# Small scratch operations added on VectorE and GpSimd around the layernorm statistics and the V staging of a quaternion-attention plus MoE kernel

A Trainium2 kernel in raw Bass, reviewed for correctness before it was run.

## The reference

~~~python
import numpy as np
import jax
import jax.numpy as jnp
def _softmax(x, axis=-1):
    return jax.nn.softmax(x, axis=axis)
def _gelu(x):
    return jax.nn.gelu(x, approximate=True)
def _silu(x):
    return jax.nn.silu(x)
def _sigmoid(x):
    return jax.nn.sigmoid(x)
def _layernorm(x, axis=-1, eps=1e-05):
    m = jnp.mean(x, axis=axis, keepdims=True)
    v = jnp.var(x, axis=axis, keepdims=True)
    return (x - m) / jnp.sqrt(v + eps)
def _scatter_add(tgt, idx, src, axis=0):
    return tgt.at[idx].add(src)
def _segment_sum(src, seg, n):
    return jax.ops.segment_sum(src, seg, n)
kernel_name = 'mk_seq_postln_d1_jaxref_r4_94e149'
def setup_inputs(seed: int=0):
    np.random.seed(seed)
    _w = jnp.asarray
    def _L0_attn_setup():
        import jax, jax.numpy as jnp
        import numpy as np
        EMBED_DIM = 256
        NUM_HEADS = 16
        def quat_norm(q, eps=1e-06):
            r, i, j, k = jnp.split(q, 4, axis=-1)
            n = jnp.sqrt(r * r + i * i + j * j + k * k + eps)
            return jnp.concatenate([r / n, i / n, j / n, k / n], axis=-1)
        def quat_linear(x, W, b):
            B, T, D = x.shape
            D4 = D // 4
            xs = x.reshape(B, T, 4, D4)
            A = jnp.einsum('btcd,wdo->btcwo', xs, W) + b
            r = A[:, :, 0, 0] - A[:, :, 1, 1] - A[:, :, 2, 2] - A[:, :, 3, 3]
            i = A[:, :, 1, 0] + A[:, :, 0, 1] + A[:, :, 3, 2] - A[:, :, 2, 3]
            j = A[:, :, 2, 0] - A[:, :, 3, 1] + A[:, :, 0, 2] + A[:, :, 1, 3]
            k = A[:, :, 3, 0] + A[:, :, 2, 1] - A[:, :, 1, 2] + A[:, :, 0, 3]
            return jnp.concatenate([r, i, j, k], axis=-1)
        key = jax.random.key(seed)
        ks = jax.random.split(key, 10)
        B, T, D = (2, 512, EMBED_DIM)
        D4 = D // 4
        s = 0.02
        x = jax.random.normal(ks[0], (B, T, D), dtype=jnp.float32)
        def proj(kw, kb):
            W = jax.random.normal(kw, (4, D4, D4), dtype=jnp.float32) * s
            b = jax.random.normal(kb, (4, D4), dtype=jnp.float32) * s
            return (W, b)
        qW, qb = proj(ks[1], ks[2])
        kW, kb = proj(ks[3], ks[4])
        vW, vb = proj(ks[5], ks[6])
        oW, ob = proj(ks[7], ks[8])
        J = jax.random.normal(ks[9], (D,), dtype=jnp.float32) * 0.01
        return {'x': x, 'qW': qW, 'qb': qb, 'kW': kW, 'kb': kb, 'vW': vW, 'vb': vb, 'oW': oW, 'ob': ob, 'J': J}
    _L0_attn_in = _L0_attn_setup()
    def _L0_ffn_setup():
        import jax, jax.numpy as jnp
        import numpy as np
        E = 16
        G = 4
        EPG = E // G
        K = 4
        TOPK_GROUP = 2
        PER_GROUP_K = K // TOPK_GROUP
        def _route(xf, router_w, correction_bias):
            S = xf.shape[0]
            logits = xf @ router_w.T
            scores = jax.nn.sigmoid(logits)
            sb = scores + correction_bias
            grp_top = jax.lax.top_k(sb.reshape(S, G, EPG), PER_GROUP_K)[0]
            group_scores = grp_top.sum(axis=-1)
            _, group_idx = jax.lax.top_k(group_scores, TOPK_GROUP)
            group_mask = jnp.zeros((S, G), sb.dtype).at[jnp.arange(S)[:, None], group_idx].set(1.0)
            score_mask = jnp.broadcast_to(group_mask[:, :, None], (S, G, EPG)).reshape(S, E)
            masked = jnp.where(score_mask > 0, sb, -jnp.inf)
            _, topk_idx = jax.lax.top_k(masked, K)
            w = jnp.take_along_axis(scores, topk_idx, axis=1)
            w = w / (w.sum(axis=-1, keepdims=True) + 1e-20)
            return (topk_idx, w, scores)
        key = jax.random.key(seed)
        ks = jax.random.split(key, 9)
        B, T, C, H, HS = (2, 256, 256, 64, 512)
        std = 0.02
        return {'x': jax.random.normal(ks[0], (B, T, C), jnp.float32), 'router_w': jax.random.normal(ks[1], (E, C), jnp.float32) * std, 'correction_bias': jnp.zeros((E,), jnp.float32), 'gate_w': jax.random.normal(ks[2], (E, C, H), jnp.float32) * std, 'up_w': jax.random.normal(ks[3], (E, C, H), jnp.float32) * std, 'down_w': jax.random.normal(ks[4], (E, H, C), jnp.float32) * std, 'shared_gate_w': jax.random.normal(ks[5], (HS, C), jnp.float32) * std, 'shared_up_w': jax.random.normal(ks[6], (HS, C), jnp.float32) * std, 'shared_down_w': jax.random.normal(ks[7], (C, HS), jnp.float32) * std}
    _L0_ffn_in = _L0_ffn_setup()
    _d = {'L0_attn_x': _L0_attn_in['x'], 'L0_attn_qW': _L0_attn_in['qW'], 'L0_attn_qb': _L0_attn_in['qb'], 'L0_attn_kW': _L0_attn_in['kW'], 'L0_attn_kb': _L0_attn_in['kb'], 'L0_attn_vW': _L0_attn_in['vW'], 'L0_attn_vb': _L0_attn_in['vb'], 'L0_attn_oW': _L0_attn_in['oW'], 'L0_attn_ob': _L0_attn_in['ob'], 'L0_attn_J': _L0_attn_in['J'], 'L0_ffn_router_w': _L0_ffn_in['router_w'], 'L0_ffn_correction_bias': _L0_ffn_in['correction_bias'], 'L0_ffn_gate_w': _L0_ffn_in['gate_w'], 'L0_ffn_up_w': _L0_ffn_in['up_w'], 'L0_ffn_down_w': _L0_ffn_in['down_w'], 'L0_ffn_shared_gate_w': _L0_ffn_in['shared_gate_w'], 'L0_ffn_shared_up_w': _L0_ffn_in['shared_up_w'], 'L0_ffn_shared_down_w': _L0_ffn_in['shared_down_w']}
    _x0 = _d['L0_attn_x']
    _d['L0_attn_x'] = jax.random.normal(jax.random.fold_in(jax.random.key(seed), 1), (16, 1024, 256), dtype=_x0.dtype)
    del _x0
    return _d
def reference(L0_attn_x, L0_attn_qW, L0_attn_qb, L0_attn_kW, L0_attn_kb, L0_attn_vW, L0_attn_vb, L0_attn_oW, L0_attn_ob, L0_attn_J, L0_ffn_router_w, L0_ffn_correction_bias, L0_ffn_gate_w, L0_ffn_up_w, L0_ffn_down_w, L0_ffn_shared_gate_w, L0_ffn_shared_up_w, L0_ffn_shared_down_w):
    def _L0_attn_ref(x, qW, qb, kW, kb, vW, vb, oW, ob, J):
        import jax, jax.numpy as jnp
        import numpy as np
        EMBED_DIM = 256
        NUM_HEADS = 16
        def quat_norm(q, eps=1e-06):
            r, i, j, k = jnp.split(q, 4, axis=-1)
            n = jnp.sqrt(r * r + i * i + j * j + k * k + eps)
            return jnp.concatenate([r / n, i / n, j / n, k / n], axis=-1)
        def quat_linear(x, W, b):
            B, T, D = x.shape
            D4 = D // 4
            xs = x.reshape(B, T, 4, D4)
            A = jnp.einsum('btcd,wdo->btcwo', xs, W) + b
            r = A[:, :, 0, 0] - A[:, :, 1, 1] - A[:, :, 2, 2] - A[:, :, 3, 3]
            i = A[:, :, 1, 0] + A[:, :, 0, 1] + A[:, :, 3, 2] - A[:, :, 2, 3]
            j = A[:, :, 2, 0] - A[:, :, 3, 1] + A[:, :, 0, 2] + A[:, :, 1, 3]
            k = A[:, :, 3, 0] + A[:, :, 2, 1] - A[:, :, 1, 2] + A[:, :, 0, 3]
            return jnp.concatenate([r, i, j, k], axis=-1)
        B, T, D = x.shape
        H = NUM_HEADS
        Dh = D // H
        scale = Dh ** (-0.5)
        q = quat_norm(quat_linear(x, qW, qb))
        k = quat_norm(quat_linear(x, kW, kb))
        v = quat_linear(x, vW, vb)
        q_ = q.reshape(B, T, H, Dh)
        k_ = k.reshape(B, T, H, Dh)
        v_ = v.reshape(B, T, H, Dh)
        scores = jnp.einsum('bthd,bshd->bhts', q_, k_) * scale
        scores = scores + jnp.mean(jnp.sin(J[:T])) * 0.1
        attn = jax.nn.softmax(scores, axis=-1)
        out = jnp.einsum('bhts,bshd->bthd', attn, v_).reshape(B, T, D)
        return quat_linear(out, oW, ob)
    def _L0_ffn_ref(x, router_w, correction_bias, gate_w, up_w, down_w, shared_gate_w, shared_up_w, shared_down_w):
        import jax, jax.numpy as jnp
        import numpy as np
        E = 16
        G = 4
        EPG = E // G
        K = 4
        TOPK_GROUP = 2
        PER_GROUP_K = K // TOPK_GROUP
        def _route(xf, router_w, correction_bias):
            S = xf.shape[0]
            logits = xf @ router_w.T
            scores = jax.nn.sigmoid(logits)
            sb = scores + correction_bias
            grp_top = jax.lax.top_k(sb.reshape(S, G, EPG), PER_GROUP_K)[0]
            group_scores = grp_top.sum(axis=-1)
            _, group_idx = jax.lax.top_k(group_scores, TOPK_GROUP)
            group_mask = jnp.zeros((S, G), sb.dtype).at[jnp.arange(S)[:, None], group_idx].set(1.0)
            score_mask = jnp.broadcast_to(group_mask[:, :, None], (S, G, EPG)).reshape(S, E)
            masked = jnp.where(score_mask > 0, sb, -jnp.inf)
            _, topk_idx = jax.lax.top_k(masked, K)
            w = jnp.take_along_axis(scores, topk_idx, axis=1)
            w = w / (w.sum(axis=-1, keepdims=True) + 1e-20)
            return (topk_idx, w, scores)
        B, T, C = x.shape
        S = B * T
        xf = x.reshape(S, C)
        sg = xf @ shared_gate_w.T
        su = xf @ shared_up_w.T
        shared_out = jax.nn.silu(sg) * su @ shared_down_w.T
        topk_idx, w, _scores = _route(xf, router_w, correction_bias)
        combine = jnp.zeros((S, E), xf.dtype).at[jnp.arange(S)[:, None], topk_idx].add(w)
        g = jnp.einsum('sc,ech->esh', xf, gate_w)
        u = jnp.einsum('sc,ech->esh', xf, up_w)
        h = jax.nn.silu(g) * u
        hw = h * combine.T[:, :, None]
        routed = jnp.einsum('esh,ehc->sc', hw, down_w)
        return (shared_out + routed).reshape(B, T, C)
    x = L0_attn_x
    x = _layernorm(x + _L0_attn_ref(x, L0_attn_qW, L0_attn_qb, L0_attn_kW, L0_attn_kb, L0_attn_vW, L0_attn_vb, L0_attn_oW, L0_attn_ob, L0_attn_J), axis=-1)
    x = _layernorm(x + _L0_ffn_ref(x, L0_ffn_router_w, L0_ffn_correction_bias, L0_ffn_gate_w, L0_ffn_up_w, L0_ffn_down_w, L0_ffn_shared_gate_w, L0_ffn_shared_up_w, L0_ffn_shared_down_w), axis=-1)
    return x
_drawn_inputs = setup_inputs
def setup_inputs(seed=0):
    import zlib
    import numpy as np
    out = dict(_drawn_inputs(seed))
    spreads = {'L0_ffn_correction_bias': (0.0, 0.8)}
    factors = {'L0_attn_qW': 8.0,
     'L0_attn_qb': 27.069,
     'L0_attn_kW': 8.0,
     'L0_attn_kb': 59.987,
     'L0_attn_vW': 8.0,
     'L0_attn_vb': 4.179,
     'L0_attn_oW': 4.023,
     'L0_ffn_router_w': 8.0,
     'L0_ffn_gate_w': 8.0,
     'L0_ffn_up_w': 8.0,
     'L0_ffn_down_w': 8.0,
     'L0_attn_J': 64.0,
     'L0_ffn_shared_gate_w': 7.5,
     'L0_ffn_shared_up_w': 7.475,
     'L0_ffn_shared_down_w': 7.505}
    for name, (base, spread) in spreads.items():
        noise = np.random.default_rng([zlib.crc32(name.encode()), seed]).standard_normal(out[name].shape)
        drawn = base * np.exp(spread * noise) if base else spread * noise
        out[name] = jnp.asarray(drawn.astype(out[name].dtype))
    for name, factor in factors.items():
        out[name] = (out[name] * factor).astype(out[name].dtype)
    return out
~~~

## The kernel before

This version passed the check below.

Parts that the change does not touch are left out, as marked.

~~~python
from contextlib import ExitStack
import concourse.bass as bass
import numpy as np
from concourse import mybir
ALU = mybir.AluOpType
ACT = mybir.ActivationFunctionType
F32 = mybir.dt.float32
F16 = mybir.dt.float16
BF16 = mybir.dt.bfloat16
AX = mybir.AxisListType.X
P = 128
B, T, D = 16, 1024, 256
HEADS, DH, COMP = 16, 16, 64
NHG = 4
ST = T // P
QS = 256.0
SIGN = {(1, 0): -1.0, (2, 0): -1.0, (3, 0): -1.0, (2, 1): -1.0, (3, 2): -1.0, (1, 3): -1.0}
NTOK = B * T
TB = 512
NTB = NTOK // TB
SUB = TB // P
E, EH, HS = 16, 64, 512
CR, CS = E * EH // P, HS // P
CH = CR + CS
RSQRT = ("x", "half", "y0", "u1", "v1", "y1", "u2", "v2", "y2", "u3", "v3", "y3")
def rsqrt(dve, V, S, rnd, last, y, x, u, eps, scale):
# ... lines 27 to 29 left out
    S.wait(dve, rnd, last)
    step(V.tensor_scalar(u, x, eps, scale, ALU.add, ALU.mult))
    S.wait(dve, rnd, "x")
    step(V.tensor_scalar(y.bitcast(I32), u.bitcast(I32), 1, None, ALU.logical_shift_right))
    S.wait(dve, rnd, "half")
    step(V.tensor_scalar(y.bitcast(I32), y.bitcast(I32), -1.0, float(0x5f3759df), ALU.mult, ALU.add))
    for n in (1, 2, 3):
        S.wait(dve, rnd, f"y{n - 1}")
        step(V.tensor_tensor(x, y, y, ALU.mult))
        S.wait(dve, rnd, f"u{n}")
        step(V.scalar_tensor_tensor(out=x, in0=x, scalar=-0.5, in1=u, op0=ALU.mult, op1=ALU.mult))
        S.wait(dve, rnd, f"v{n}")
        step(V.scalar_tensor_tensor(out=y, in0=x, scalar=1.5, in1=y, op0=ALU.add, op1=ALU.mult))
class Steps:
    def __init__(self, sem, names):
        self.sem, self.at, self.n = sem, {s: i + 1 for i, s in enumerate(names)}, len(names)
    def wait(self, eng, rnd, step):
        eng.wait_ge(self.sem, rnd * self.n + self.at[step])
def small_math(eng, nc, sem):
    count = [0]
    def link(ins):
        ins.then_inc(sem, 1)
        count[0] += 1
        eng.wait_ge(sem, count[0])
    return link, count
def attention(nc, x, qW, qb, kW, kb, vW, vb, oW, ob, J, x1):
    xrows = x.rearrange("b t d -> (b t) d")
    with ExitStack() as ctx:
        def sb(name, shape, dt=F32):
            return ctx.enter_context(nc.sbuf_tensor(name, shape, dt))
        def sem(name):
            return ctx.enter_context(nc.semaphore(name))
        kst = sb("k_stat", [P, 2, HEADS // 2, 2, T], F16)
        qmv = sb("q_mov", [P, 2, HEADS // 2, T], F16)
        vall = sb("v_all", [P, 2, ST, D])
        vstat = sb("v_stat", [P, ST, 4, 2, DH])
        prob = sb("prob", [P, 8, T])
        osb = sb("osb", [P, T])
        rden = sb("rden", [P, 2, 16])
        ot = sb("ot", [P, T])
        ysb = sb("y", [P, 2, ST, D])
        xt = sb("x_tile", [P, 2, D])
        xT = sb("xT", [P, 2, P])
        qkb = sb("qkb", [P, 2, 4, COMP])
        qkn = sb("qkn", [P, 2, 4, COMP])
        n2 = sb("n2", [P, 2, COMP])
        rn = sb("rn", [P, 2, COMP])
        nu = sb("nu", [P, 2, COMP])
        parts = sb("parts", [P, 2, HEADS, 4, DH], F16)
        wqkv = sb("wqkv", [P, 2, 3, D])
        wo = sb("wo", [P, NHG, D])
        bqkv = sb("bqkv", [P, 3, D])
        bo = sb("bo", [P, D])
        id32 = sb("id32", [P, P])
        id16 = sb("id16", [P, P], F16)
        jt = sb("jt", [P, 4])
        st6 = sb("st6", [P, ST, 6])
        mv = sb("mv", [P, ST, 2])
        rstd = sb("rstd", [P, ST])
        ru = sb("ru", [P, ST])
        base = prob[:, 0:3, :].rearrange("p a b -> p (a b)")
        wbase = base[:, 0:768].rearrange("p (m w o) -> p m w o", m=3, w=4)
        wobase = base[:, 768:1024].rearrange("p (w o) -> p w o", w=4)
        bbase = base[:, 1024:2048].rearrange("p (m w o) -> p m w o", m=4, w=4)
        jrow = base[:, 2048:2304]
        jk = base[:, 2304:2560]
        psS = ctx.enter_context(nc.psum_tensor("psS", [P, 2, T], F32))
        psO = ctx.enter_context(nc.psum_tensor("psO", [P, 2, 512], F32))
        pr0 = ctx.enter_context(nc.psum_tensor("pr0", [P, 512], F32))
        pr1 = ctx.enter_context(nc.psum_tensor("pr1", [P, 512], F32))
        pr0h = pr0[:].bitcast(F16)
        pr1h = pr1[:].bitcast(F16)
        w_loaded = sem("w_loaded")
        pool_setup = sem("pool_setup")
        dve_setup = sem("dve_setup")
        act_setup = sem("act_setup")
        x_loaded = [sem(f"x_loaded{k}") for k in range(2)]
        y_loaded = sem("y_loaded")
        y_biased = sem("y_biased")
        x1_stored = sem("x1_stored")
        scores_done = sem("scores_done")
        exp_done = sem("exp_done")
        pv_done = sem("pv_done")
        v_staged = sem("v_staged")
        proj_done = sem("proj_done")
        proj_added = sem("proj_added")
        PE_PREP = Steps(sem("pe_prep"), ["xT", "qk", "v", "qT", "kT"])
        DV_PREP = Steps(sem("dve_prep"), ["xT", "qk", "v", "n2", *RSQRT, "norm", "qhi", "khi0", "khi1", "qlo",
                                          "klo0", "klo1", "qT", "kT0", "kT1"])
        PL_PREP = Steps(sem("pool_prep"), ["sq"])
        DV_LN = Steps(sem("dve_ln"), [f"stats{s}" for s in range(ST)] + [f"mean{s}" for s in range(ST)] + [*RSQRT]
                      + [f"out{s}" for s in range(ST)])
        DV_NORM = Steps(sem("dve_norm"), ["o0", "o1", "r0", "m0", "r1", "m1", "n0", "n1"])
        NW = 6 + 4 + 4 + 1
        block = ctx.enter_context(nc.Block())
        def each_iteration(eng, prologue, body, tail, batch_end=lambda b, par: None):
            def batch(b, par, edge):
                body(b * 4, 0, b, par, edge)
                with eng.Fori(1, NHG) as hg:
                    body(b * 4 + hg, hg, b, par, edge)
                batch_end(b, par)
            prologue()
            batch(0, 0, "first")
            with eng.Fori(0, (B - 2) // 2) as b2:
                for odd in range(2):
                    batch(b2 * 2 + 1 + odd, 1 - odd, "")
            batch(B - 1, 1, "last")
            tail()
        def is_first(hg):
            return isinstance(hg, int)
        OGROUPS = [(1, 0, [(0, 1)], 0), (2, 0, [(1, 0), (2, 1)], 1), (2, 1, [(3, 0)], 1), (4, 0, [(4, 1)], 3),
                   (5, 0, [(5, 1)], 4), (6, 0, [(6, 0), (7, 1)], 5)]
        NOG = len(OGROUPS)
        @block.sync
        def _(sp):
# ... lines 145 to 155 left out
                sp.dma_start(xt[:, k, :], xrows[bass.ds(u * P, P), :]).then_inc(x_loaded[k], 16)
            def prologue():
                for k in range(2):
                    load_x(0, k, k, False)
                with sp.Fori(1, 4) as r:
                    for k in range(2):
                        load_x(r, k, r * 2 + k, True)
            def body(g, hg, b, par, edge):
                if edge != "last":
                    for k in range(2):
                        load_x(g + 4, k, (g + 4) * 2 + k, True)
                if is_first(hg):
                    if edge != "first":
                        sp.wait_ge(x1_stored, b * 16)
                    sp.dma_start(ysb[:, par], token_tiles(xrows, b)).then_inc(y_loaded, 16)
            def token_tiles(rows, b):
                return rows[bass.ds(b * T, T), :].rearrange("(s p) d -> p s d", p=P)
            def store(b, par):
                DV_LN.wait(sp, b, f"out{ST - 1}")
                sp.dma_start(token_tiles(x1, b), ysb[:, par]).then_inc(x1_stored, 16)
            def batch_end(b, par):
                if isinstance(b, int) and b == 0:
                    sp.sem_inc(x1_stored, 16)
                else:
                    store(b - 1, 1 - par)
            def tail():
                store(B - 1, 1)
                sp.wait_ge(x1_stored, 16 * (B + 1))
            each_iteration(sp, prologue, body, tail, batch_end)
        @block.gpsimd
        def _(pool):
            link, _c = small_math(pool, nc, pool_setup)
            link(nc.gpsimd.memset(id32[:], 0.0))
            link(nc.gpsimd.affine_select(out=id32[:], in_=id32[:], compare_op=ALU.not_equal, fill=1.0, base=0,
                                         pattern=[[-1, P]], channel_multiplier=1))
            link(nc.gpsimd.tensor_copy(id16[:], id32[:]))
            for par in range(2):
                link(nc.gpsimd.memset(kst[64:128, par, :, 0, :].bitcast(F32), 0.0))
                link(nc.gpsimd.memset(kst[0:64, par, :, 1, :].bitcast(F32), 0.0))
            assert _c[0] == POOL_SETUP
            pool.wait_ge(dve_setup, DVE_SETUP)
            def prep(u):
                DV_PREP.wait(pool, u, "qk")
                nc.gpsimd.tensor_tensor(qkn[:], qkb[:], qkb[:], ALU.mult).then_inc(PL_PREP.sem, 1)
            def stage_v(g, hg, par, s, first):
                if not first:
                    pool.wait_ge(pv_done, (g - 1) * 2 * ST + 2 * s + 2)
                src = vall[:, par, s, bass.ds(hg * COMP, COMP)].rearrange("p (j d) -> p j d", j=4)
                nc.gpsimd.tensor_copy(vstat[:, s, :, 0, :], src).then_inc(v_staged, 1)
            def prologue():
                with pool.Fori(0, 4) as r:
                    for k in range(2):
                        prep(r * 2 + k)
            def body(g, hg, b, par, edge):
                if is_first(hg):
                    DV_PREP.wait(pool, b * ST + ST - 1, "v")
                for s in range(ST):
                    stage_v(g, hg, par, s, is_first(hg) and edge == "first")
                if edge != "last":
                    prep((g + 4) * 2)
                    prep((g + 4) * 2 + 1)
                if is_first(hg):
                    pool.wait_ge(y_loaded, b * 16 + 16)
                    for s in range(ST):
                        nc.gpsimd.tensor_tensor(ysb[:, par, s], ysb[:, par, s], bo[:], ALU.add).then_inc(y_biased, 1)
            each_iteration(pool, prologue, body, lambda: None)
        @block.scalar
        def _(act):
            act.wait_ge(dve_setup, J_REDUCED)
            nc.scalar.activation(jk, jrow, ACT.Sin).then_inc(act_setup, 1)
            act.wait_ge(dve_setup, J_SUMMED)
            nc.scalar.activation(jt[:, 1:2], jt[:, 0:1], ACT.Exp, scale=0.1 / D).then_inc(act_setup, 1)
            def body(g, hg, b, par, edge):
                for n in range(4 * ST):
                    act.wait_ge(scores_done, g * 32 + n + 1)
                    if n % 4 == 0 and not (is_first(hg) and edge == "first" and n < 8):
                        act.wait_ge(pv_done, g * 2 * ST + (n // 4) * 2 - 2)
                    nc.scalar.activation(prob[:, n % 8, :], psS[:, n % 2, :], ACT.Exp,
                                         scale=DH ** -0.5 / (QS * QS)).then_inc(exp_done, 1)
            each_iteration(act, lambda: None, body, lambda: None)
        @block.vector
        def _(dve):
            V = nc.vector
            link, c = small_math(dve, nc, dve_setup)
            dve.wait_ge(w_loaded, 16 * NW)
            TWO_PI, MAGIC = float(2 * np.pi), 12582912.0
            link(V.tensor_scalar(jk, jrow, 1.0 / TWO_PI, MAGIC, ALU.mult, ALU.add))
            link(V.tensor_scalar(jk, jk, MAGIC, None, ALU.subtract))
            link(V.scalar_tensor_tensor(out=jrow, in0=jk, scalar=-6.28125, in1=jrow, op0=ALU.mult, op1=ALU.add))
            link(V.scalar_tensor_tensor(out=jrow, in0=jk, scalar=-(TWO_PI - 6.28125), in1=jrow, op0=ALU.mult, op1=ALU.add))
            link(V.tensor_scalar(jrow, jrow, 3.1415925, -3.1415925, ALU.min, ALU.max))
            assert c[0] == J_REDUCED
            dve.wait_ge(act_setup, 1)
            link(V.tensor_reduce(jt[:, 0:1], jk, AX, ALU.add))
            assert c[0] == J_SUMMED
            dve.wait_ge(act_setup, 2)
            ec = jt[:, 1:2]
            for i in range(4):
                rows = slice(64 * (i % 2), 64 * (i % 2) + 64)
                for o in range(4):
                    sgn = SIGN.get((i, o), 1.0)
                    cols = slice(o * COMP, o * COMP + COMP)
                    link(V.tensor_scalar(wqkv[rows, i // 2, :, cols], wbase[rows, :, o ^ i, :], sgn, None, ALU.mult))
                    if i == 0 and o == 0:
                        link(V.memset(wo[:], 0.0))
                    for j in range(4):
                        r = slice(32 * j, 32 * j + DH)
                        link(V.tensor_scalar(wo[r, i, cols], wobase[r, o ^ i, :], sgn, None, ALU.mult))
                    for dst, src in ((bqkv[:, :, cols], bbase[:, 0:3, o ^ i, :]), (bo[:, cols], bbase[:, 3, o ^ i, :])):
                        if i == 0:
                            link(V.tensor_copy(dst, src))
                        else:
                            link(V.tensor_tensor(dst, dst, src, ALU.add if sgn > 0 else ALU.subtract))
            link(V.tensor_scalar(bqkv[:, 2], bqkv[:, 2], ec, None, ALU.mult))
            link(V.memset(vstat[:], 1.0))
            link(V.tensor_scalar(vstat[:, :, :, 1, :].rearrange("p s j d -> p (s j) d"), vstat[:, :, :, 1, :].rearrange("p s j d -> p (s j) d"), ec, None, ALU.mult))
            assert c[0] == DVE_SETUP, c[0]
            dve.sem_inc(proj_added, 1)
            def step(S, ins):
                ins.then_inc(S.sem, 1)
            S = DV_PREP
# ... lines 277 to 286 left out
            def prep_v(u, par, s, g):
# ... lines 288 to 290 left out
                step(S, V.scalar_tensor_tensor(out=vall[:, par, s, :], in0=pr0[:, 0:256], scalar=ec, in1=bqkv[:, 2],
                                               op0=ALU.mult, op1=ALU.add))
            def prep_n(u):
                PL_PREP.wait(dve, u, "sq")
                step(S, V.tensor_reduce(n2[:], qkn[:].rearrange("p m c o -> p m o c"), AX, ALU.add))
            def prep_c(u):
                rsqrt(dve, V, S, u, "n2", rn[:], n2[:], nu[:], 1e-6, 1.0 / (QS * QS))
                S.wait(dve, u, RSQRT[-1])
                for_m = rn[:].unsqueeze(2).to_broadcast([P, 2, 4, COMP])
                step(S, V.tensor_tensor(qkn[:], qkb[:], for_m, ALU.mult))
                S.wait(dve, u, "norm")
                q, k = by_head(qkn, 0), by_head(qkn, 1)
                step(S, V.tensor_copy(hi_q, q.unsqueeze(2).to_broadcast([P, HEADS, 2, DH])))
                for t in (0, 2):
                    step(S, V.tensor_copy(parts[:, 1, :, t, :], k))
                S.wait(dve, u, "khi1")
                step(S, V.tensor_tensor(lo_q, q.unsqueeze(2).to_broadcast([P, HEADS, 2, DH]), hi_q, ALU.subtract))
                for t in (1, 3):
                    step(S, V.tensor_tensor(parts[:, 1, :, t, :], k, parts[:, 1, :, 0, :], ALU.subtract))
            def prep_d(u, par, s):
                tok = bass.ds(s * P, P)
                PE_PREP.wait(dve, u, "qT")
                step(S, V.tensor_copy(qmv[:, par, :, tok], pr1h.rearrange("p (a t) -> p a t", t=P)))
                PE_PREP.wait(dve, u, "kT")
                for e in range(2):
                    r = slice(64 * e, 64 * e + 64)
                    step(S, V.tensor_copy(kst[r, par, :, e, tok], pr0h[r].rearrange("p (a t) -> p a t", t=P)))
            def norm(g):
                N = DV_NORM
                for h in range(2):
                    dve.wait_ge(pv_done, g * 2 * ST + 2 * ST - 1 + h)
                    step(N, V.transpose(osb[:, 512 * h:512 * h + 512], psO[:, h, :]))
                for h in range(2):
                    blocks = osb[:, 512 * h:512 * h + 512].rearrange("p (b r) -> p b r", r=32)
                    N.wait(dve, g, f"o{h}")
                    step(N, V.reciprocal(rden[:, h], blocks[:, :, DH]))
                    N.wait(dve, g, f"r{h}")
                    step(N, V.tensor_tensor(blocks, blocks, rden[:, h].unsqueeze(2).to_broadcast([P, 16, 32]), ALU.mult))
                for h in range(2):
                    cols = slice(512 * h, 512 * h + 512)
                    N.wait(dve, g, f"m{h}")
                    step(N, V.transpose(ot[:, cols], osb[:, cols]))
            def add_proj(g, par, i):
                _, bank, items, _ = OGROUPS[i]
                dve.wait_ge(proj_done, g * NOG + i + 1)
                t0, c0 = items[0]
                n = len(items)
                src = (pr1 if bank else pr0)[:, 256 * c0:256 * (c0 + n)]
                dst = ysb[:, par, t0:t0 + n].rearrange("p s d -> p (s d)")
                V.tensor_tensor(dst, dst, src, ALU.add).then_inc(proj_added, 1)
            def ln(n, par):
                dve.wait_ge(proj_added, (n + 1) * NHG * NOG + 1)
                for s in range(ST):
                    step(DV_LN, V.bn_stats(st6[:, s, :], ysb[:, par, s, :]))
                DV_LN.wait(dve, n, f"stats{ST - 1}")
                for s in range(ST):
                    step(DV_LN, V.bn_aggr(mv[:, s, :], st6[:, s, :]))
                rsqrt(dve, V, DV_LN, n, f"mean{ST - 1}", rstd[:], mv[:, :, 1], ru[:], 1e-5, 1.0)
                DV_LN.wait(dve, n, RSQRT[-1])
                for s in range(ST):
                    step(DV_LN, V.tensor_scalar(ysb[:, par, s, :], ysb[:, par, s, :], mv[:, s, 0:1], rstd[:, s:s + 1],
                                                ALU.subtract, ALU.mult))
            def prologue():
                with dve.Fori(0, 4) as r:
                    for k in range(2):
                        u, s = r * 2 + k, r * 2 + k
                        prep_a(u)
                        prep_b(u)
                        prep_v(u, 0, s, None)
                        prep_n(u)
                        prep_c(u)
                        prep_d(u, 0, s)
            def body(g, hg, b, par, edge):
                po = 1 - par if is_first(hg) else par
                nxt = 1 - par
                prep, proj = edge != "last", not (is_first(hg) and edge == "first")
                if proj:
                    norm(g - 1)
                    if not is_first(hg):
                        dve.wait_ge(y_biased, b * ST + ST)
                for k in range(2):
                    u, s = (g + 4) * 2 + k, hg * 2 + k
                    if prep:
                        prep_a(u)
                    if k == 1 and proj:
                        add_proj(g - 1, po, 3)
                    if prep:
                        prep_b(u)
                        prep_v(u, nxt, s, None if edge == "first" else b * NHG * ST)
                    if proj:
                        add_proj(g - 1, po, 4 if k else 0)
                    if prep:
                        prep_n(u)
                    if proj:
                        add_proj(g - 1, po, 5 if k else 1)
                        if k == 0:
                            add_proj(g - 1, po, 2)
                    if prep:
                        prep_c(u)
                        prep_d(u, nxt, s)
                if is_first(hg) and proj:
                    ln(b - 1, po)
            def tail():
# ... lines 394 to 399 left out
        def _(pe):
            pe.wait_ge(dve_setup, DVE_SETUP)
            pe.wait_ge(pool_setup, POOL_SETUP)
            def transposes_x(u, k, r):
                pe.wait_ge(x_loaded[k], r * 16 + 16)
                for a in range(2):
                    mm = pe.transpose(pr0[:, P * a:P * a + P], xt[:, k, P * a:P * a + P], id32[:])
                mm.then_inc(PE_PREP.sem, 1)
            def project(u):
# ... lines 409 to 498 left out
J_REDUCED, J_SUMMED = 5, 6
DVE_SETUP = 6 + 16 * 7 + 1 + 3
POOL_SETUP = 3 + 4
def feed_forward(nc, x1, rw, cb, gw, uw, dw, sgw, suw, sdw, out):
    with ExitStack() as ctx:
        def sb(name, shape, dt=F32):
            return ctx.enter_context(nc.sbuf_tensor(name, shape, dt))
        def ps(name, shape):
            return ctx.enter_context(nc.psum_tensor(name, shape, F32))
        def sem(name):
            return ctx.enter_context(nc.semaphore(name))
        wg = sb("w_gate", [P, 2, CH, P])
        wu = sb("w_up", [P, 2, CH, P])
        wd = sb("w_down", [P, CH, D])
        wr = sb("w_router", [P, 2, E])
        sgl = sb("sg_load", [P, CS, D])
        sul = sb("su_load", [P, CS, D])
        sdl = sb("sd_load", [P, 2, HS])
        rl = sb("r_load", [P, D])
        cbias = sb("c_bias", [P, E])
        id32 = sb("id32b", [P, P])
        idb = sb("idb", [P, P], BF16)
        lower = sb("lower", [P, E, E])
        pick = sb("pick", [P, CR, P], BF16)
        xb = sb("xb", [P, 2, SUB, D])
        xT = sb("xTb", [P, 2, 2, TB])
        cT = sb("cT", [P, 2, TB], BF16)
        sig = sb("sig", [P, 2, TB])
        hid = sb("hid", [P, 2, TB])
        sc = sb("sc", [P, SUB, E])
        sbias = sb("sbias", [P, SUB, E])
        masked = sb("masked", [P, SUB, E])
        w = sb("w", [P, SUB, E])
        mx = sb("mx", [P, SUB * 4, 2])
        mn = sb("mn", [P, SUB * 4, 2])
        tp = sb("tp", [P, 4, SUB * 4])
        gsum = sb("gsum", [P, SUB, 4])
        gmask = sb("gmask", [P, SUB, 4])
        gpen = sb("gpen", [P, SUB, 4])
        cg = sb("cg", [P, 2, SUB, 4, 4])
        ce = sb("ce", [P, 2, SUB, E, E])
        wsum = sb("wsum", [P, SUB])
        comb = sb("comb", [P, SUB, P], BF16)
        y = sb("yb", [P, SUB, D])
        st6 = sb("st6b", [P, SUB, 6])
        mv = sb("mvb", [P, SUB, 2])
        rstd = sb("rstdb", [P, SUB])
        ru = sb("rub", [P, SUB])
        psG, psU, psD = ps("psG", [P, 2, TB]), ps("psU", [P, 2, TB]), ps("psD", [P, 2, TB])
        psC, psF = ps("psC", [P, TB]), ps("psF", [P, TB])
        psFh = psF[:].bitcast(BF16)
        w_loaded = sem("fw_loaded")
        pool_setup, pe_setup, dve_setup = sem("fpool_setup"), sem("fpe_setup"), sem("fdve_setup")
        x_loaded = [sem(f"fx_loaded{k}") for k in range(2)]
        stored = sem("stored")
        PE_F = Steps(sem("pe_front"), ["x0", "x1", "logits", "comb"])
        AC_F = Steps(sem("act_front"), ["x0", "x1", "sigmoid"])
        RSTEPS = ["sb", "mx", "mn", "top1", "t2a", "t2b", "top2", "gsum", "ggt", "geq", "gtie", "gall", "grank",
                  "gmask", "gpen", "m1", "masked", "egt", "eeq", "etie", "eall", "erank", "esel", "w", "ws", "wr", "rec",
                  "comb", "c1", "r1", "c2", "r2", "c3", "cT"]
        DV_F = Steps(sem("dve_front"), RSTEPS)
        PE_C = Steps(sem("pe_chunk"), [f"{n}{c}" for c in range(CH) for n in ("gate", "up", "comb")[:3 if c < CR else 2]])
        down_done = sem("down_done")
        sig_done = sem("sig_done")
        DV_C = Steps(sem("dve_chunk"), [f"{n}{c}" for c in range(CH) for n in ("g", "u", "h")[:3 if c < CR else 2]])
        DV_L = Steps(sem("dve_lnb"), ["y"] + [f"s{i}" for i in range(SUB)] + [f"a{i}" for i in range(SUB)] + [*RSQRT]
                     + [f"n{i}" for i in range(SUB)])
        NW = 4 + 1 + 3 + 1 + 1
        NS = 7
        block = ctx.enter_context(nc.Block())
        def tiles(eng, prologue, main, tail):
            prologue()
            main(0, 0, "first")
            with eng.Fori(0, (NTB - 2) // 2) as h:
                for odd in range(2):
                    main(h * 2 + 1 + odd, 1 - odd, "")
            main(NTB - 1, 1, "last")
            tail()
        def rows(a, i):
            return a[bass.ds(i * TB, TB), :].rearrange("(s p) d -> p s d", p=P)
        def step(S, ins):
            ins.then_inc(S.sem, 1)
        def last_of(c):
            return f"h{c}" if c < CR else f"u{c}"
        @block.sync
        def _(sp):
            def load(i, k):
                sp.dma_start(xb[:, k], rows(x1, i)).then_inc(x_loaded[k], 16)
            def prologue():
                load(0, 0)
                sp.dma_start(rl[0:E], rw).then_inc(w_loaded, 16)
                sp.dma_start(sgl[:], sgw.rearrange("(s p) d -> p s d", p=P)).then_inc(w_loaded, 16)
                sp.dma_start(sul[:], suw.rearrange("(s p) d -> p s d", p=P)).then_inc(w_loaded, 16)
                sp.dma_start(sdl[:], sdw.rearrange("(s p) d -> p s d", p=P)).then_inc(w_loaded, 16)
                sp.dma_start(cbias[:], cb.partition_broadcast(P)).then_inc(w_loaded, 16)
                for src, dst in ((gw, wg), (uw, wu)):
# ... lines 595 to 612 left out
            tiles(sp, prologue, main, tail)
        @block.gpsimd
        def _(pool):
            link, c = small_math(pool, nc, pool_setup)
            link(nc.gpsimd.memset(id32[:], 0.0))
            link(nc.gpsimd.affine_select(out=id32[:], in_=id32[:], compare_op=ALU.not_equal, fill=1.0, base=0,
                                         pattern=[[-1, P]], channel_multiplier=1))
            link(nc.gpsimd.tensor_copy(idb[:], id32[:]))
            link(nc.gpsimd.memset(lower[:], 1.0))
            link(nc.gpsimd.affine_select(out=lower[:], in_=lower[:], compare_op=ALU.is_gt, fill=0.0, base=0,
                                         pattern=[[1, E], [-1, E]], channel_multiplier=0))
            link(nc.gpsimd.memset(pick[:], 0.0))
            for part in range(3):
                v = pick[:].rearrange("p c (e h) -> p c e h", e=2)
                link(nc.gpsimd.affine_select(out=v, in_=v, compare_op=ALU.not_equal, fill=1.0, base=-E * part,
                                             pattern=[[-2, CR], [-1, 2], [0, EH]], channel_multiplier=1))
            link(nc.gpsimd.memset(comb[:], 0.0))
            assert c[0] == FPOOL_SETUP
        @block.scalar
# ... lines 632 to 654 left out
        def _(dve):
            V = nc.vector
# ... lines 657 to 667 left out
            def router_steps(i, k):
# ... lines 669 to 685 left out
                def s1():
                    other, own = gsum[:].unsqueeze(2).to_broadcast(four), gsum[:].unsqueeze(3).to_broadcast(four)
                    tt(i, "ggt", cg[:, 0], other, own, ALU.is_gt, "gsum")
                    tt(i, "geq", cg[:, 1], other, own, ALU.is_equal)
                    tt(i, "gtie", cg[:, 1], cg[:, 1], lower[:, 0:4, 0:4].unsqueeze(1).to_broadcast(four), ALU.mult, "geq")
                    tt(i, "gall", cg[:, 0], cg[:, 0], cg[:, 1], ALU.add, "gtie")
                    DV_F.wait(dve, i, "gall")
# ... lines 693 to 695 left out
                    DV_F.wait(dve, i, "gmask")
                    step(DV_F, V.tensor_scalar(gpen[:], gmask[:], 1.0, 1e30, ALU.subtract, ALU.mult))
                    tt(i, "m1", g3, sb3, gm3, ALU.mult, "gpen")
                    tt(i, "masked", g3, g3, gp3, ALU.add, "m1")
                def s2():
# ... lines 701 to 703 left out
                def s3():
                    tt(i, "etie", ce[:, 1], ce[:, 1], lower[:].unsqueeze(1).to_broadcast(full), ALU.mult, "eeq")
                    tt(i, "eall", ce[:, 0], ce[:, 0], ce[:, 1], ALU.add, "etie")
                def s4():
                    DV_F.wait(dve, i, "eall")
                    step(DV_F, V.tensor_reduce(w[:], ce[:, 0], AX, ALU.add))
                    DV_F.wait(dve, i, "erank")
                    step(DV_F, V.tensor_scalar(masked[:], w[:], 4.0, None, ALU.is_lt))
                    tt(i, "w", w[:], sc[:], masked[:], ALU.mult, "esel")
                    DV_F.wait(dve, i, "w")
                    step(DV_F, V.tensor_reduce(wsum[:], w[:], AX, ALU.add))
                    DV_F.wait(dve, i, "ws")
                    step(DV_F, V.tensor_scalar(wsum[:], wsum[:], 1e-20, None, ALU.add))
                def s5():
                    DV_F.wait(dve, i, "wr")
                    step(DV_F, V.reciprocal(wsum[:], wsum[:]))
                return s0, s1, s2, s3, s4, s5
            def combine(i, k):
                c1, c2, c3 = (comb[:, :, E * n:E * n + E] for n in range(3))
                tt(i, "comb", w[:], w[:], wsum[:].unsqueeze(2).to_broadcast([P, SUB, E]), ALU.mult, "rec")
                DV_F.wait(dve, i, "comb")
                step(DV_F, V.tensor_copy(c1, w[:]))
                tt(i, "r1", w[:], w[:], c1, ALU.subtract, "c1")
                DV_F.wait(dve, i, "r1")
                step(DV_F, V.tensor_copy(c2, w[:]))
                tt(i, "r2", w[:], w[:], c2, ALU.subtract, "c2")
                DV_F.wait(dve, i, "r2")
                step(DV_F, V.tensor_copy(c3, w[:]))
            def copy_comb(i, k):
                PE_F.wait(dve, i, "comb")
                step(DV_F, V.tensor_copy(cT[:, k, :], psFh[:, 0:TB]))
            def chunk(i, k, c, edge):
                dve.wait_ge(sig_done, i * CH + c + 1)
                step(DV_C, V.tensor_tensor(sig[:, c % 2], sig[:, c % 2], psG[:, c % 2], ALU.mult))
                PE_C.wait(dve, i, f"up{c}")
                if c >= 2 or edge != "first":
                    dve.wait_ge(down_done, i * CH + c - 1)
                DV_C.wait(dve, i, f"g{c}")
                step(DV_C, V.tensor_tensor(hid[:, c % 2], sig[:, c % 2], psU[:, c % 2], ALU.mult))
                if c < CR:
                    PE_C.wait(dve, i, f"comb{c}")
                    DV_C.wait(dve, i, f"u{c}")
                    step(DV_C, V.tensor_tensor(hid[:, c % 2], hid[:, c % 2], psC[:], ALU.mult))
            def residual(i, k):
                dve.wait_ge(down_done, i * CH + CH)
                dve.wait_ge(stored, i * 16 + 16)
                step(DV_L, V.tensor_tensor(y[:].rearrange("p s d -> p (s d)"), psD[:].rearrange("p a b -> p (a b)"),
                                           xb[:, k].rearrange("p s d -> p (s d)"), ALU.add))
            def norm_stats(i):
                DV_L.wait(dve, i, "y")
                for s in range(SUB):
                    step(DV_L, V.bn_stats(st6[:, s, :], y[:, s, :]))
                DV_L.wait(dve, i, f"s{SUB - 1}")
                for s in range(SUB):
                    step(DV_L, V.bn_aggr(mv[:, s, :], st6[:, s, :]))
            def norm_out(i):
                rsqrt(dve, V, DV_L, i, f"a{SUB - 1}", rstd[:], mv[:, :, 1], ru[:], 1e-5, 1.0)
                DV_L.wait(dve, i, RSQRT[-1])
                for s in range(SUB):
                    step(DV_L, V.tensor_scalar(y[:, s, :], y[:, s, :], mv[:, s, 0:1], rstd[:, s:s + 1],
                                               ALU.subtract, ALU.mult))
            def prologue():
                for s in router_steps(0, 0):
                    s()
                combine(0, 0)
                copy_comb(0, 0)
            def main(i, k, edge):
                steps = router_steps(i + 1, 1 - k)
                for c in range(CH):
                    chunk(i, k, c, edge)
                    if edge != "first":
                        if c == 0:
                            residual(i - 1, 1 - k)
                        if c == 1:
                            norm_stats(i - 1)
                        if c == 2:
                            norm_out(i - 1)
                    if edge != "last":
                        if c == 6:
                            steps[0]()
                            steps[1]()
                        if c == 7:
                            steps[2]()
                        if c == 8:
                            steps[3]()
                        if c == 9:
                            steps[4]()
                            steps[5]()
                            combine(i + 1, 1 - k)
                if edge != "last":
                    copy_comb(i + 1, 1 - k)
            def tail():
                residual(NTB - 1, 1)
                norm_stats(NTB - 1)
                norm_out(NTB - 1)
            tiles(dve, prologue, main, tail)
        @block.tensor
        def _(pe):
            pe.wait_ge(pool_setup, FPOOL_SETUP)
            pe.wait_ge(w_loaded, 16 * NW)
            for a in range(2):
                mm = pe.transpose(psC[:, E * a:E * a + E], rl[0:E, P * a:P * a + P], id32[0:E, 0:E])
            mm.then_inc(pe_setup, 1)
            for src, dst in ((sgl, psG), (sul, psU)):
                for a in range(2):
                    for s in range(CS):
                        mm = pe.transpose(dst[:, a, P * s:P * s + P], src[:, s, P * a:P * a + P], id32[:])
                    mm.then_inc(pe_setup, 1)
            for r in range(2):
                for s in range(CS):
                    mm = pe.transpose(psD[:, r, P * s:P * s + P], sdl[:, r, P * s:P * s + P], id32[:])
                mm.then_inc(pe_setup, 1)
            def front_x(i, k, a, load):
# ... lines 817 to 820 left out
                for s in range(SUB):
                    mm = pe.transpose(psF[:, P * s:P * s + P], xb[:, k, s, P * a:P * a + P], id32[:])
                step(PE_F, mm)
            def front_logits(i, k):
# ... lines 825 to 887 left out
FPOOL_SETUP = 10
_INS = ["L0_attn_x", "L0_attn_qW", "L0_attn_qb", "L0_attn_kW", "L0_attn_kb", "L0_attn_vW", "L0_attn_vb", "L0_attn_oW",
        "L0_attn_ob", "L0_attn_J", "L0_ffn_router_w", "L0_ffn_correction_bias", "L0_ffn_gate_w", "L0_ffn_up_w",
        "L0_ffn_down_w", "L0_ffn_shared_gate_w", "L0_ffn_shared_up_w", "L0_ffn_shared_down_w"]
def program(nc, ins, out):
    x, qW, qb, kW, kb, vW, vb, oW, ob, J, rw, cb, gw, uw, dw, sgw, suw, sdw = ins
    x1 = nc.dram_tensor("x1", (NTOK, D), F32, kind="Internal").ap()
    attention(nc, x, qW, qb, kW, kb, vW, vb, oW, ob, J, x1)
    feed_forward(nc, x1, rw, cb, gw, uw, dw, sgw, suw, sdw, out.rearrange("b t d -> (b t) d"))
def kernel(**inputs):
# ... lines 898 to 901 left out
    for name in _INS:
        a = np.ascontiguousarray(inputs[name])
        arrays[f"in_{name}"] = a
        ins.append(nc.dram_tensor(f"in_{name}", a.shape, mybir.dt.from_np(a.dtype), kind="ExternalInput").ap())
    out = nc.dram_tensor("out", (B, T, D), F32, kind="ExternalOutput").ap()
# ... lines 907 to 909 left out
~~~

## The change

The change places one short independent instruction between a semaphore wait and the instruction that consumes the data it guards. On VectorE, a memset of a one-column scratch tensor goes between the `bn_stats` wait and the first `bn_aggr`, in both layernorms. On GpSimd, a one-column multiply of the identity goes between the `pv_done` wait and the copy that restages V. The results go to `spare` and `pspare`, which nothing reads, so the computation and the semaphore protocol stay as they were.

~~~diff
--- before.py
+++ after.py
@@ -86,8 +86,10 @@
         st6 = sb("st6", [P, ST, 6])
         mv = sb("mv", [P, ST, 2])
         rstd = sb("rstd", [P, ST])
         ru = sb("ru", [P, ST])
+        spare = sb("spare", [P, 1])
+        pspare = sb("pspare", [P, ST])
         base = prob[:, 0:3, :].rearrange("p a b -> p (a b)")
         wbase = base[:, 0:768].rearrange("p (m w o) -> p m w o", m=3, w=4)
         wobase = base[:, 768:1024].rearrange("p (w o) -> p w o", w=4)
         bbase = base[:, 1024:2048].rearrange("p (m w o) -> p m w o", m=4, w=4)
@@ -199,8 +201,9 @@
                 nc.gpsimd.tensor_tensor(qkn[:], qkb[:], qkb[:], ALU.mult).then_inc(PL_PREP.sem, 1)
             def stage_v(g, hg, par, s, first):
                 if not first:
                     pool.wait_ge(pv_done, (g - 1) * 2 * ST + 2 * s + 2)
+                    nc.gpsimd.tensor_tensor(pspare[:, s:s + 1], id32[:, 0:1], id32[:, 0:1], ALU.mult)
                 src = vall[:, par, s, bass.ds(hg * COMP, COMP)].rearrange("p (j d) -> p j d", j=4)
                 nc.gpsimd.tensor_copy(vstat[:, s, :, 0, :], src).then_inc(v_staged, 1)
             def prologue():
                 with pool.Fori(0, 4) as r:
@@ -342,8 +345,9 @@
                 dve.wait_ge(proj_added, (n + 1) * NHG * NOG + 1)
                 for s in range(ST):
                     step(DV_LN, V.bn_stats(st6[:, s, :], ysb[:, par, s, :]))
                 DV_LN.wait(dve, n, f"stats{ST - 1}")
+                V.memset(spare[:], 0.0)
                 for s in range(ST):
                     step(DV_LN, V.bn_aggr(mv[:, s, :], st6[:, s, :]))
                 rsqrt(dve, V, DV_LN, n, f"mean{ST - 1}", rstd[:], mv[:, :, 1], ru[:], 1e-5, 1.0)
                 DV_LN.wait(dve, n, RSQRT[-1])
@@ -543,8 +547,9 @@
         st6 = sb("st6b", [P, SUB, 6])
         mv = sb("mvb", [P, SUB, 2])
         rstd = sb("rstdb", [P, SUB])
         ru = sb("rub", [P, SUB])
+        spare = sb("spareb", [P, 1])
         psG, psU, psD = ps("psG", [P, 2, TB]), ps("psU", [P, 2, TB]), ps("psD", [P, 2, TB])
         psC, psF = ps("psC", [P, TB]), ps("psF", [P, TB])
         psFh = psF[:].bitcast(BF16)
         w_loaded = sem("fw_loaded")
@@ -753,8 +758,9 @@
                 DV_L.wait(dve, i, "y")
                 for s in range(SUB):
                     step(DV_L, V.bn_stats(st6[:, s, :], y[:, s, :]))
                 DV_L.wait(dve, i, f"s{SUB - 1}")
+                V.memset(spare[:], 0.0)
                 for s in range(SUB):
                     step(DV_L, V.bn_aggr(mv[:, s, :], st6[:, s, :]))
             def norm_out(i):
                 rsqrt(dve, V, DV_L, i, f"a{SUB - 1}", rstd[:], mv[:, :, 1], ru[:], 1e-5, 1.0)
~~~

## The check

The check is the build for the chip, then a run in the instruction-level simulator with its race detector on. The run must end, and the outputs must be finite and agree with the reference within bounds. The ways it can end:

A. it passes
B. a data race: two accesses to the same memory (SBUF, PSUM or DRAM) that nothing orders, a PSUM bank conflict among them
C. a semaphore race: a wait that different increments can meet, or an increment or clear that is not ordered with a wait and can change what the wait sees
D. deadlock or hang: instructions wait on each other for ever, whether the build finds the cycle, the simulator stops, or the run times out
E. NaN or inf turns up in an output or on the way
F. wrong values: finite, but they differ from the reference by more than the check allows
G. a read of memory that was never written or still holds another tile's data, or an access out of bounds
H. the build refuses the kernel: no space, an operand or instruction that the hardware rules do not allow, or a check of the builder such as low-precision accumulation
I. the chip stops the program with an error

## The review, before the run

**Semaphores.** None of the three new instructions has a `then_inc`, and no wait value changes. `DV_LN`, `DV_L`, `v_staged`, `pv_done` and `PL_PREP` therefore keep the same number of increments per round. The `Steps` name lists are untouched, and `DVE_SETUP` and `POOL_SETUP` count only linked setup instructions. The new instructions add no waits, so they create no deadlock and no ambiguous wait.

**Space.** The attention phase is the tight one.
- The large tensors are `kst` 65536, `qmv` 32768, `prob` 32768, `vall` 16384 and `ysb` 16384 bytes per partition.
- With the rest, the old total is about 204,496 bytes. `spare` adds 4 and `pspare` adds 32, giving about 204,532.
- The Trainium skill's SBUF page gives about 208 KiB usable (212,992 bytes), which leaves roughly 8 KB even with padding.
- The feed-forward phase uses about 96.6 KB.
- The new tensors come last among the SBUF allocations of each phase, so nothing earlier moves.

**Reads.** The Pool multiply reads `id32[:, 0:1]` twice. `id32` is written only in the Pool setup, where `link` waits after every instruction. PE only reads it afterwards. `spare` and `pspare` are never read, so no uninitialised read or wrong value can come from them.

**Shapes and rules.** `pspare[:, s:s + 1]` has s from 0 to 7 inside `[P, ST]` with ST = 8. All operands are fp32 in SBUF, start at partition 0 and span 128 partitions. Pool touches no PSUM. The argument order matches the existing `tensor_tensor` and `memset` calls.

**Reuse of `pspare`.** This deserves the least trust, because the write has no increment of its own and is repeated every head group.
- Within one group the eight writes go to different columns, so they do not overlap.
- Column s is next written in the following group, after `pool.wait_ge(pv_done, (g - 1) * 2 * ST + 2 * s + 2)`.
- That count means PE has finished both PV halves for s of the previous group. PE needed that group's `v_staged` increment for s, as the existing reuse of `vstat` already requires.
- The increment is on the `tensor_copy` directly behind the scratch write in the same Pool queue.
- The chain is scratch write, copy, `v_staged`, PV matmul, `pv_done`, next scratch write.
- It holds if an engine's later completion covers its earlier instructions. The same column also stays on the same lanes.
- For the very first group, `first` is true and no scratch write is issued.

**Reuse of `spare`.** The memset is followed by eight `bn_aggr` (four in feed-forward), which increment `DV_LN` or `DV_L`. Then `rsqrt` makes VectorE wait for the last `mean`/`a` step. The next memset is a whole layernorm later. Only VectorE writes it, so again the order rests on in-order completion of one engine. A detector that demanded a personal signal from each instruction would report a write-write pair here or on `pspare`.

**Dependencies around the insertions.**
- `bn_aggr` still follows the wait on `stats7` or `s3` in program order, with only the memset between.
- The `vstat` copy still follows the `pv_done` wait.
- The memset does not touch `st6`, `mv` or `ysb`.

**Phase change.** `spareb` sits at about 96.5 KB, over what was `qmv` in attention. Other feed-forward tensors already reuse attention addresses across the `Block` boundary. The attention scratch sits above 204 KB, which feed-forward never reaches.

**Numerics and time.** No live value changes. The added work is about 500 one-column Pool multiplies and 48 one-column memsets.

Chances: A 0.85, B 0.10, C 0.01, D 0.01, E 0.003, F 0.007, G 0.005, H 0.01, I 0.005.

Forecast: A

## The result

The version passed the check.

## An earlier try

An earlier version of this change failed with a data race:

~~~text
RaceCondition: Single-core race (core 0)
WRITE(pspare) without proper synchronization with prior op WRITE(pspare) which is Pool instruction #43, but this WRITE is only synchronized with Pool instructions through #33.
Prior Instruction I-456 :  PL TensorTensor wait:S[pv_done]>=R[Pool_tmp_453] out=[dt.float32@pspare_set:[[1, 128], [1, 1]]] in=[dt.float32@id32_set:[[128, 128], [1, 1]], dt.float32@id32_set:[[128, 128], [1, 1]]] op=AluOpType.mult 
Current Instruction I-467 :  PL TensorTensor wait:S[pv_done]>=R[Pool_tmp_464] out=[dt.float32@pspare_set:[[1, 128], [1, 1]]] in=[dt.float32@id32_set:[[128, 128], [1, 1]], dt.float32@id32_set:[[128, 128], [1, 1]]] op=AluOpType.mult 
~~~

From that version to this one:

~~~diff
--- before.py
+++ after.py
@@ -82,19 +82,19 @@
         bo = sb("bo", [P, D])
         id32 = sb("id32", [P, P])
         id16 = sb("id16", [P, P], F16)
         jt = sb("jt", [P, 4])
         st6 = sb("st6", [P, ST, 6])
         mv = sb("mv", [P, ST, 2])
         rstd = sb("rstd", [P, ST])
         ru = sb("ru", [P, ST])
         spare = sb("spare", [P, 1])
-        pspare = sb("pspare", [P, 1])
+        pspare = sb("pspare", [P, ST])
         base = prob[:, 0:3, :].rearrange("p a b -> p (a b)")
         wbase = base[:, 0:768].rearrange("p (m w o) -> p m w o", m=3, w=4)
         wobase = base[:, 768:1024].rearrange("p (w o) -> p w o", w=4)
         bbase = base[:, 1024:2048].rearrange("p (m w o) -> p m w o", m=4, w=4)
         jrow = base[:, 2048:2304]
         jk = base[:, 2304:2560]
         psS = ctx.enter_context(nc.psum_tensor("psS", [P, 2, T], F32))
         psO = ctx.enter_context(nc.psum_tensor("psO", [P, 2, 512], F32))
         pr0 = ctx.enter_context(nc.psum_tensor("pr0", [P, 512], F32))
@@ -196,19 +196,19 @@
                 link(nc.gpsimd.memset(kst[0:64, par, :, 1, :].bitcast(F32), 0.0))
             assert _c[0] == POOL_SETUP
             pool.wait_ge(dve_setup, DVE_SETUP)
             def prep(u):
                 DV_PREP.wait(pool, u, "qk")
                 nc.gpsimd.tensor_tensor(qkn[:], qkb[:], qkb[:], ALU.mult).then_inc(PL_PREP.sem, 1)
             def stage_v(g, hg, par, s, first):
                 if not first:
                     pool.wait_ge(pv_done, (g - 1) * 2 * ST + 2 * s + 2)
-                    nc.gpsimd.tensor_tensor(pspare[:], id32[:, 0:1], id32[:, 0:1], ALU.mult)
+                    nc.gpsimd.tensor_tensor(pspare[:, s:s + 1], id32[:, 0:1], id32[:, 0:1], ALU.mult)
                 src = vall[:, par, s, bass.ds(hg * COMP, COMP)].rearrange("p (j d) -> p j d", j=4)
                 nc.gpsimd.tensor_copy(vstat[:, s, :, 0, :], src).then_inc(v_staged, 1)
             def prologue():
                 with pool.Fori(0, 4) as r:
                     for k in range(2):
                         prep(r * 2 + k)
             def body(g, hg, b, par, edge):
                 if is_first(hg):
                     DV_PREP.wait(pool, b * ST + ST - 1, "v")
~~~

## Which parts matter

Each of these was run through the same check:

- the change without its part at lines 346 to 346 (from `for s in range(ST):`) of the kernel before: passed the check
- the change without its part at lines 757 to 757 (from `for s in range(SUB):`) of the kernel before: passed the check

## Why

**The Pool scratch write.** This is the risky place, and the earlier try decides it. With `pspare = sb("pspare", [P, 1])` and `tensor_tensor(pspare[:], ...)`, every call of `stage_v` with `first` false wrote the same column. The detector reported a WRITE against a prior WRITE that "is Pool instruction #43, but this WRITE is only synchronized with Pool instructions through #33". Two writes from one queue therefore did not count as ordered by program order alone.

The wait before the write does not close that gap. It reads `pool.wait_ge(pv_done, (g - 1) * 2 * ST + 2 * s + 2)`. With g = 2 the values are 18 for s = 0 and 20 for s = 1. Both are reached by the PV work of group 1, which needs nothing that Pool issues in group 2. The s = 1 write therefore waits on nothing that follows the s = 0 write of its own group.

The present version writes `pspare[:, s:s + 1]` in a tensor of width `ST`, so the eight writes of a group touch eight different columns. Column s is written again one group later. By then the wait demands that both PV halves for s of the previous group are counted.

Those halves read the `vstat` slice that the copy directly behind the scratch write produced, and that copy carries `.then_inc(v_staged, 1)`. The chain is scratch write, copy, `v_staged`, PV matmul, `pv_done`, next scratch write. The PE side of the chain lies in lines left out, so its waits and increments are inferred from the counts used elsewhere.

The scratch write has no increment of its own, so the chain relies on a later Pool completion covering an earlier instruction. The words "through #33" fit a detector that credits a signal with everything up to an instruction. The pass fits this too.

A scratch with fewer than `ST` columns, for example indexed by `s % 2`, would again repeat a column inside one group. The same wait would not cover that (not run).

**The VectorE scratch writes.** `V.memset(spare[:], 0.0)` runs once per layernorm, not once per s. It is followed by `bn_aggr` steps that increment `DV_LN` or `DV_L`. `rsqrt` then begins with `S.wait(dve, rnd, last)`, where `last` is the final `mean` or `a` step. VectorE has thus waited on an instruction behind the memset long before the next layernorm writes the same column. A memset placed inside a per-s loop on one column, with no wait in between, would have the shape of the failed try (not run).

Leaving out the attention memset passed, and leaving out the feed-forward memset passed. Neither one is needed for this check, and neither hides a fault of the other part.

**Counts, reads and space.** None of the new instructions carries an increment, so every `Steps` round and every wait value stays as it was in the version that passed. Nothing reads `spare` or `pspare`, so no output can depend on them. `id32` is written only in Pool setup, under `link`. The extra space is 36 bytes per partition in attention and 4 in feed-forward.

**What is not settled.** No run gives the scratch instructions a use: the kernel before passed without any of them. No run leaves out only the Pool part of this version. How the detector tracks one engine's completions is read from a single message and the passes.

## On a chip

No chip run is shown. The Trainium skill's GPSIMD page says that consecutive Pool instructions are no barrier between the Q7 cores, and its VectorE page says that an intervening DVE instruction can hide a missing wait; here semaphore waits remain in place and the scratch values are never read, so the code shows no new dependence on either effect. What the extra instructions do to timing on the chip is open; no run shown measures it.

## The review in hindsight

The forecast was right. Two steps decided it: "Within one group the eight writes go to different columns, so they do not overlap", and the chain "scratch write, copy, `v_staged`, PV matmul, `pv_done`, next scratch write". The first is exactly what the earlier try lacked, and the review also picked `pspare` reuse as the place deserving least trust.

One point stayed open in the review: "A detector that demanded a personal signal from each instruction would report a write-write pair here or on `pspare`." The pass answers it for this check, since none of the three scratch writes has an increment and no race was reported.

The review did not say that the `pv_done` wait gives no order between two writes of the same group. That is why, with this wait alone, the width must be at least `ST`, and the threshold `(g - 1) * 2 * ST + 2 * s + 2` shows it before any run.

## What to carry to other kernels

When an instruction with an otherwise unused output is added, treat that output as a real buffer: two writes to it from the same engine can be reported as a race even if nobody reads it. For two compute writes on VectorE, ScalarE or GpSimd, check that an explicit drain of that engine stands between them, or that some wait between them depends on the completion increment of the first one or of a later compute instruction on that engine. A wait that looks back a whole trip can order reuse across trips but does not by itself order writes within a trip, so give each write inside the trip its own column or add a wait.
